# A change to a kernel

A Trainium2 kernel in Tile. Each change is traced through the code before it is run; then its result is given, and at the end why.

## The inputs

The reference program's inputs, by name, type and shape:

~~~text
L0_attn_hidden_states: float32 [4, 256, 512]
L0_attn_Wq: float32 [4096, 512]
L0_attn_bq: float32 [4096]
L0_attn_Wk: float32 [1024, 512]
L0_attn_bk: float32 [1024]
L0_attn_Wv: float32 [1024, 512]
L0_attn_bv: float32 [1024]
L0_attn_Wo: float32 [512, 4096]
L0_attn_M: float32 [8, 128, 128]
L0_attn_z: float32 [8, 128]
L0_ffn_W_base: float32 [512, 512]
L0_ffn_b_base: float32 [512]
L0_ffn_W_router: float32 [8, 512]
L0_ffn_A: float32 [8, 16, 512]
L0_ffn_B: float32 [8, 512, 16]
L1_attn_in_proj_w: float32 [18560, 512]
L1_attn_conv_w: float32 [10240, 1, 4]
L1_attn_conv_b: float32 [10240]
L1_attn_dt_bias: float32 [128]
L1_attn_A_log: float32 [128]
L1_attn_D: float32 [128]
L1_attn_norm_w: float32 [8192]
L1_attn_out_proj_w: float32 [512, 8192]
L1_ffn_W_up: float32 [512, 512]
L1_ffn_gate_w: float32 [4, 512]
L1_ffn_expert_bias: float32 [4]
L1_ffn_lora_A: float32 [4, 8, 512]
L1_ffn_lora_B: float32 [4, 512, 8]
~~~

## The kernel

This version passes the check below.

~~~python
from contextlib import ExitStack
import concourse.bass as bass
import concourse.tile as tile
from concourse import mybir
from concourse.masks import make_identity, make_lower_triangular, make_upper_triangular
from concourse._compat import with_exitstack
F32 = mybir.dt.float32
AF = mybir.ActivationFunctionType
ALU = mybir.AluOpType
AX = mybir.AxisListType
P = 128
NTOK = 1024
DM = 512
KT = DM // P
NT = NTOK // P
NKV = 8
NG = 4
NB = 4
SEQ = 256
NPAIR = 64
NGRP = 8
PPG = NPAIR // NGRP
INTER = 8192
TAPS = 4
PER_OUT = 4
T_GATE, T_X, T_B, T_C, T_DT = 0, 64, 128, 136, 144
@with_exitstack
def model_kernel(ctx: ExitStack, tc: tile.TileContext, a: dict, out: bass.AP):
    nc = tc.nc
    const = ctx.enter_context(tc.tile_pool(name="const", bufs=1))
    small = ctx.enter_context(tc.tile_pool(name="small", bufs=3))
    winp = ctx.enter_context(tc.tile_pool(name="winp", bufs=2))
    woutp = ctx.enter_context(tc.tile_pool(name="woutp", bufs=2))
    dram = ctx.enter_context(tc.tile_pool(name="dram", bufs=1, space=bass.MemoryType.DRAM))
    x = []
    acc = const.tile([P, NT, DM], F32, tag="acc", name="acc")
    x_d = dram.tile([NTOK, DM], F32, tag="x_d", name="x_d")
    xnT = const.tile([P, KT, NTOK], F32, tag="xnT", name="xnT")
    ident = const.tile([P, P], F32, tag="ident", name="ident")
    make_identity(nc, ident)
    tri_le = const.tile([P, P], F32, tag="tri_le", name="tri_le")
    make_upper_triangular(nc, tri_le)
    tri_gt = const.tile([P, P], F32, tag="tri_gt", name="tri_gt")
    make_lower_triangular(nc, tri_gt, diag=False)
    ones = const.tile([P, 1], F32, tag="ones", name="ones")
    nc.vector.memset(ones, 1.0)
    eps = const.tile([P, 1], F32, tag="eps", name="eps")
    nc.vector.memset(eps, 1e-5)
    rank = const.tile([P, 8], F32, tag="rank", name="rank")
    for e in range(8):
        nc.vector.memset(rank[:, e : e + 1], float(8 - e))
    def toks(t):
        return slice(t * P, (t + 1) * P)
    def flat(ps):
        return ps.rearrange("p a b -> p (a b)")
    def chunks(ap):
        return ap.rearrange("p (b c l) -> p b c l", c=2, l=P)
    def mm_features(ps, w, nfeat=KT):
        for n in range(2):
            for k in range(nfeat):
                nc.tensor.matmul(
                    ps[:, n, :],
                    lhsT=w[:, k, :],
                    rhs=xnT[:, k, n * 512 : (n + 1) * 512],
                    start=(k == 0),
                    stop=(k == nfeat - 1),
                )
    def layernorm(t, psum, xnp):
        st = small.tile([P, 6], F32, tag="ln_st", name=f"ln_st{t}")
        nc.vector.bn_stats(st, x[t])
        mv = small.tile([P, 2], F32, tag="ln_mv", name=f"ln_mv{t}")
        nc.vector.bn_aggr(mv, st)
        sd = small.tile([P, 1], F32, tag="ln_sd", name=f"ln_sd{t}")
        nc.scalar.activation(sd, mv[:, 1:2], AF.Sqrt, bias=eps, scale=1.0)
        rs = small.tile([P, 1], F32, tag="ln_rs", name=f"ln_rs{t}")
        nc.vector.reciprocal(rs, sd)
        xn = xnp.tile([P, DM], F32, tag="xn", name=f"xn{t}")
        nc.vector.tensor_scalar(xn, x[t], mv[:, 0:1], rs, ALU.subtract, ALU.mult)
        ps = psum.tile([P, 512], F32, tag="mm1", name=f"ln_ps{t}")
        for k in range(KT):
            nc.tensor.transpose(ps[:, toks(k)], xn[:, toks(k)], ident)
        nc.scalar.copy(xnT[:, :, toks(t)], ps.rearrange("p (k t) -> p k t", k=KT))
    def bcast(ap, shape):
        return ap.unsqueeze(len(shape) - 1).to_broadcast(shape)
    def bcast_mid(ap, shape):
        return ap.unsqueeze(1).to_broadcast(shape)
    def first_max(pool, v, E, name):
        sh = [P, NT, E]
        mx = pool.tile([P, NT], F32, tag="fm_mx", name=f"{name}_mx")
        nc.vector.tensor_reduce(mx, v, AX.X, ALU.max)
        sc = pool.tile(sh, F32, tag="fm_sc", name=f"{name}_sc")
        nc.vector.tensor_tensor(sc, v, bcast(mx, sh), ALU.is_equal)
        nc.vector.tensor_tensor(sc, sc, bcast_mid(rank[:, :E], sh), ALU.mult)
        ms = pool.tile([P, NT], F32, tag="fm_ms", name=f"{name}_ms")
        nc.vector.tensor_reduce(ms, sc, AX.X, ALU.max)
        oh = pool.tile(sh, F32, tag="fm_oh", name=f"{name}_oh")
        nc.vector.tensor_tensor(oh, sc, bcast(ms, sh), ALU.is_equal)
        return mx, oh
    def lora_mixture(name, E, R, w_base, w_cat, w_up, route, psum, pool, done):
        ER = E * R
        lg = pool.tile([P, NT, E], F32, tag="lg", name=f"{name}_lg")
        h = pool.tile([P, NT, P], F32, tag="e", name=f"{name}_h")
        if ER < P:
            nc.gpsimd.memset(h, 0.0)
        for t in range(NT):
            ps = psum.tile([P, 512], F32, tag="mm1", name=f"{name}_psl{t}")
            for k in range(KT):
                nc.tensor.matmul(
                    ps[:, : E + ER],
                    lhsT=xnT[:, k, toks(t)],
                    rhs=w_cat[:, k, :],
                    start=(k == 0),
                    stop=(k == KT - 1),
                )
            nc.vector.tensor_copy(lg[:, t, :], ps[:, :E])
            nc.vector.tensor_copy(h[:, t, :ER], ps[:, E : E + ER])
        hT = pool.tile([P, NTOK], F32, tag="sig", name=f"{name}_hT")
        def base(t):
            ps = psum.tile([P, 512], F32, tag="mm1", name=f"{name}_pso{t}")
            for k in range(KT):
                nc.tensor.matmul(
                    ps, lhsT=xnT[:, k, toks(t)], rhs=w_base[:, k, :], start=(k == 0), stop=False
                )
            return ps
        ahead = 3
        held = {t: base(t) for t in range(ahead)}
        cmb = route(lg)
        hv = h[:, :, :ER].rearrange("p t (e r) -> p t e r", r=R)
        nc.vector.tensor_tensor(hv, hv, cmb.unsqueeze(3).to_broadcast([P, NT, E, R]), ALU.mult)
        ps = psum.tile([P, 2, 512], F32, tag="mm2", name=f"{name}_psT")
        for t in range(NT):
            nc.tensor.transpose(flat(ps)[:, toks(t)], h[:, t, :], ident)
        nc.scalar.copy(hT, flat(ps))
        for t in range(NT):
            nc.tensor.matmul(held[t], lhsT=hT[:, toks(t)], rhs=w_up, start=False, stop=True)
            if t + ahead < NT:
                held[t + ahead] = base(t + ahead)
            nc.vector.tensor_tensor(x[t], held.pop(t), x[t], ALU.add)
            done(t)
    with ExitStack() as c0:
        cw = c0.enter_context(tc.tile_pool(name="w0", bufs=1))
        wqp = c0.enter_context(tc.tile_pool(name="wq0", bufs=3))
        stg = c0.enter_context(tc.tile_pool(name="stg0", bufs=2))
        act = c0.enter_context(tc.tile_pool(name="act0", bufs=2))
        xp = c0.enter_context(tc.tile_pool(name="x0", bufs=1))
        psum = c0.enter_context(tc.tile_pool(name="ps0", bufs=2, space=bass.MemoryType.PSUM))
        psum1 = c0.enter_context(tc.tile_pool(name="ps01", bufs=4, space=bass.MemoryType.PSUM))
        class Both:
            @staticmethod
            def tile(shape, dt, tag, name):
                return (psum if tag == "mm2" else psum1).tile(shape, dt, tag=tag, name=name)
        for t in range(NT):
            x.append(xp.tile([P, DM], F32, tag=f"x{t}", name=f"x{t}"))
            nc.sync.dma_start(out=x[t], in_=a["x"][toks(t), :])
        def load_wq(h):
            w = wqp.tile([P, KT, P], F32, tag="wq", name=f"wq{h}")
            nc.sync.dma_start(out=w, in_=a["wq"][h])
            return w
        wq = {h: load_wq(h) for h in range(3)}
        bq = cw.tile([P, NKV], F32, tag="bq", name="bq")
        nc.sync.dma_start(out=bq, in_=a["bq"])
        zz = cw.tile([P, NKV], F32, tag="z", name="z")
        nc.sync.dma_start(out=zz, in_=a["z"])
        mem = cw.tile([P, NKV, P], F32, tag="mem", name="mem")
        nc.sync.dma_start(out=mem, in_=a["M"])
        wo = cw.tile([P, NKV, DM], F32, tag="wo", name="wo")
        for h in range(NKV):
            s = stg.tile([P, NG, DM], F32, tag="wo_s", name=f"wo_s{h}")
            nc.gpsimd.dma_start(out=s, in_=a["wo"][h])
            nc.gpsimd.tensor_tensor(wo[:, h, :], s[:, 0, :], s[:, 1, :], ALU.add)
            nc.gpsimd.tensor_tensor(wo[:, h, :], wo[:, h, :], s[:, 2, :], ALU.add)
            nc.gpsimd.tensor_tensor(wo[:, h, :], wo[:, h, :], s[:, 3, :], ALU.add)
        f0_base = cw.tile([P, KT, DM], F32, tag="f0_base", name="f0_base")
        f0_cat = cw.tile([P, KT, 136], F32, tag="f0_cat", name="f0_cat")
        f0_up = cw.tile([P, DM], F32, tag="f0_up", name="f0_up")
        f0_bias = cw.tile([P, DM], F32, tag="f0_bias", name="f0_bias")
        nc.gpsimd.dma_start(out=f0_cat, in_=a["f0_cat"])
        nc.gpsimd.dma_start(out=f0_base, in_=a["f0_base"])
        nc.gpsimd.dma_start(out=f0_up, in_=a["f0_up"])
        nc.gpsimd.dma_start(out=f0_bias, in_=a["f0_bias"].to_broadcast([P, DM]))
        for t in range(NT):
            layernorm(t, Both, act)
        ret = [cw.tile([P, NTOK], F32, tag=f"ret{h}", name=f"ret{h}") for h in range(NKV)]
        sig, rtok = {}, {}
        def queries(h):
            w = wq.pop(h)
            ps = Both.tile([P, 2, 512], F32, "mm2", f"ps_q{h}")
            mm_features(ps, w)
            if h + 3 < NKV:
                wq[h + 3] = load_wq(h + 3)
            e = act.tile([P, NTOK], F32, tag="e", name=f"e{h}")
            nc.vector.tensor_scalar(e, flat(ps), bq[:, h : h + 1], 0.0, ALU.add, ALU.min)
            s = act.tile([P, NTOK], F32, tag="sig", name=f"sig{h}")
            nc.scalar.activation(s, flat(ps), AF.Relu, bias=bq[:, h : h + 1], scale=1.0)
            nc.scalar.activation(e, e, AF.Exp)
            nc.vector.tensor_tensor(s, s, e, ALU.add)
            sig[h] = s
        def retrieve(h):
            s = sig.pop(h)
            pn = Both.tile([P, 2, 512], F32, "mm2", f"ps_n{h}")
            pd = Both.tile([P, 512], F32, "mm1", f"ps_d{h}")
            for t in range(NT):
                nc.tensor.matmul(
                    pd[:, t : t + 1], lhsT=s[:, toks(t)], rhs=zz[:, h : h + 1], start=True, stop=True
                )
                nc.tensor.matmul(
                    flat(pn)[:, toks(t)], lhsT=s[:, toks(t)], rhs=mem[:, h, :], start=True, stop=True
                )
            rd = small.tile([P, NT], F32, tag="rd", name=f"rd{h}")
            nc.vector.tensor_scalar(rd, pd[:, :NT], 1e-6, None, ALU.add)
            nc.vector.reciprocal(rd, rd)
            r = act.tile([P, NT, P], F32, tag="rtok", name=f"rtok{h}")
            nc.vector.tensor_tensor(
                r, flat(pn).rearrange("p (t e) -> p t e", e=P), bcast(rd, [P, NT, P]), ALU.mult
            )
            rtok[h] = r
        def turn(h):
            r = rtok.pop(h)
            for half in range(2):
                ps = Both.tile([P, 512], F32, "mm1", f"ps_t{h}_{half}")
                for i in range(4):
                    nc.tensor.transpose(ps[:, toks(i)], r[:, half * 4 + i, :], ident)
                nc.scalar.copy(ret[h][:, half * 512 : (half + 1) * 512], ps)
        for i in range(NKV + 2):
            if i < NKV:
                queries(i)
            if 1 <= i <= NKV:
                retrieve(i - 1)
            if i >= 2:
                turn(i - 2)
        for t in range(NT):
            ps = Both.tile([P, 512], F32, "mm1", f"ps_o{t}")
            for h in range(NKV):
                nc.tensor.matmul(
                    ps, lhsT=ret[h][:, toks(t)], rhs=wo[:, h, :], start=(h == 0), stop=(h == NKV - 1)
                )
            nc.vector.tensor_tensor(x[t], ps, x[t], ALU.add)
            if t >= 1:
                layernorm(t - 1, Both, act)
        layernorm(NT - 1, Both, act)
        for t in range(NT):
            nc.gpsimd.tensor_tensor(x[t], x[t], f0_bias, ALU.add)
        def route_top2(lg):
            E = 8
            sh = [P, NT, E]
            mx = act.tile([P, NT], F32, tag="r_mx", name="r_mx")
            nc.vector.tensor_reduce(mx, lg, AX.X, ALU.max)
            p = act.tile(sh, F32, tag="r_p", name="r_p")
            nc.vector.tensor_tensor(p, lg, bcast(mx, sh), ALU.subtract)
            nc.scalar.activation(p, p, AF.Exp)
            sm = act.tile([P, NT], F32, tag="r_sm", name="r_sm")
            nc.vector.tensor_reduce(sm, p, AX.X, ALU.add)
            nc.vector.reciprocal(sm, sm)
            nc.vector.tensor_tensor(p, p, bcast(sm, sh), ALU.mult)
            p1, oh1 = first_max(act, p, E, "top1")
            rest = act.tile(sh, F32, tag="r_rest", name="r_rest")
            nc.vector.scalar_tensor_tensor(rest, oh1, -2.0, p, ALU.mult, ALU.add)
            p2, oh2 = first_max(act, rest, E, "top2")
            tot = act.tile([P, NT], F32, tag="r_tot", name="r_tot")
            nc.vector.tensor_tensor(tot, p1, p2, ALU.add)
            nc.vector.reciprocal(tot, tot)
            nc.vector.tensor_scalar(tot, tot, 2.0, None, ALU.mult)
            cmb = act.tile(sh, F32, tag="r_cmb", name="r_cmb")
            nc.vector.tensor_tensor(cmb, oh1, oh2, ALU.add)
            nc.vector.tensor_tensor(cmb, cmb, p, ALU.mult)
            nc.vector.tensor_tensor(cmb, cmb, bcast(tot, sh), ALU.mult)
            return cmb
        def then_norm(t):
            nc.sync.dma_start(out=x_d[toks(t), :], in_=x[t])
            if t >= 1:
                layernorm(t - 1, Both, act)
        lora_mixture("f0", 8, 16, f0_base, f0_cat, f0_up, route_top2, Both, act, then_norm)
        layernorm(NT - 1, Both, act)
    with ExitStack() as c1:
        cw = c1.enter_context(tc.tile_pool(name="w1", bufs=1))
        psum2 = c1.enter_context(tc.tile_pool(name="ps1", bufs=1, space=bass.MemoryType.PSUM))
        psum1 = c1.enter_context(tc.tile_pool(name="ps11", bufs=2, space=bass.MemoryType.PSUM))
        psumi = c1.enter_context(tc.tile_pool(name="ps1i", bufs=4, space=bass.MemoryType.PSUM))
        class Psum:
            @staticmethod
            def tile(shape, dt, tag, name):
                return {"mm2": psum2, "mm1": psum1, "in": psumi}[tag].tile(shape, dt, tag=tag, name=name)
        wdt = cw.tile([P, KT, P], F32, tag="wdt", name="wdt")
        nc.sync.dma_start(out=wdt, in_=a["win"][T_DT])
        convw = cw.tile([P, 80, TAPS], F32, tag="convw", name="convw")
        nc.sync.dma_start(out=convw, in_=a["convw"])
        convb = cw.tile([P, 80], F32, tag="convb", name="convb")
        nc.sync.dma_start(out=convb, in_=a["convb"])
        normw = cw.tile([P, NPAIR], F32, tag="normw", name="normw")
        nc.sync.dma_start(out=normw, in_=a["normw"])
        dd = cw.tile([P, NPAIR], F32, tag="dd", name="dd")
        nc.sync.dma_start(out=dd, in_=a["D"])
        ssq = cw.tile([P, NTOK], F32, tag="ssq", name="ssq")
        nc.gpsimd.memset(ssq, 0.0)
        dt = cw.tile([P, NT, P], F32, tag="dt", name="dt")
        cs = cw.tile([P, NT, P], F32, tag="cs", name="cs")
        dec = cw.tile([P, NB, P], F32, tag="dec", name="dec")
        cs_d = dram.tile([P, NTOK], F32, tag="cs_d", name="cs_d")
        ecs_d = dram.tile([P, NB * P], F32, tag="ecs_d", name="ecs_d")
        bcp = c1.enter_context(tc.tile_pool(name="bcp", bufs=1))
        b2 = c1.enter_context(tc.tile_pool(name="b2", bufs=2))
        wsp = c1.enter_context(tc.tile_pool(name="wsp", bufs=2))
        snp = c1.enter_context(tc.tile_pool(name="snp", bufs=1))
        b3 = c1.enter_context(tc.tile_pool(name="b3", bufs=3))
        xyp = c1.enter_context(tc.tile_pool(name="xyp", bufs=8))
        def time_steps():
            dtb = cw.tile([P, P], F32, tag="dtb", name="dtb")
            nc.sync.dma_start(out=dtb, in_=a["dt_bias"].to_broadcast([P, P]))
            na = cw.tile([P, P], F32, tag="na", name="na")
            nc.sync.dma_start(out=na, in_=a["A_log"].to_broadcast([P, P]))
            nc.scalar.activation(na, na, AF.Exp)
            ps = Psum.tile([P, 2, 512], F32, "mm2", "ps_dt")
            for t in range(NT):
                for k in range(KT):
                    nc.tensor.matmul(
                        flat(ps)[:, toks(t)],
                        lhsT=xnT[:, k, toks(t)],
                        rhs=wdt[:, k, :],
                        start=(k == 0),
                        stop=(k == KT - 1),
                    )
            sh = [P, NT, P]
            uv = b2.tile([P, 2, NT, P], F32, tag="cst", name="dt_uv")
            v, u = uv[:, 0], uv[:, 1]
            nc.vector.tensor_tensor(
                v, flat(ps).rearrange("p (t h) -> p t h", h=P), bcast_mid(dtb, sh), ALU.add
            )
            nc.scalar.activation(u, v, AF.Abs)
            nc.scalar.activation(u, u, AF.Exp, scale=-1.0)
            rs = b2.tile([P, 2, NT, P], F32, tag="cst", name="dt_rs")
            r, s2 = rs[:, 0], rs[:, 1]
            nc.vector.tensor_scalar(r, u, 2.0, None, ALU.add)
            nc.vector.reciprocal(r, r)
            nc.vector.tensor_tensor(u, u, r, ALU.mult)
            nc.vector.tensor_tensor(s2, u, u, ALU.mult)
            nc.vector.tensor_scalar(r, s2, 1.0 / 15, None, ALU.mult)
            for n in (13, 11, 9, 7, 5, 3):
                nc.vector.scalar_tensor_tensor(r, r, 1.0 / n, s2, ALU.add, ALU.mult)
            nc.vector.scalar_tensor_tensor(r, r, 1.0, u, ALU.add, ALU.mult)
            nc.vector.tensor_scalar(v, v, 0.0, None, ALU.max)
            nc.vector.scalar_tensor_tensor(dt, r, 2.0, v, ALU.mult, ALU.add)
            adt = b2.tile(sh, F32, tag="xdt", name="adt")
            nc.vector.tensor_scalar(na, na, -1.0, None, ALU.mult)
            nc.vector.tensor_tensor(adt, dt, bcast_mid(na, sh), ALU.mult)
            return adt
        def sums(adt):
            ps = Psum.tile([P, 2, 512], F32, "mm2", "ps_cs")
            for n in range(2):
                nc.tensor.matmul(
                    ps[:, n, :],
                    lhsT=tri_le,
                    rhs=adt[:, n * 4 : n * 4 + 4, :],
                    start=True,
                    stop=True,
                )
            nc.scalar.copy(cs, flat(ps).rearrange("p (t h) -> p t h", h=P))
            pr = Psum.tile([P, 512], F32, "mm1", "ps_rev")
            nc.tensor.matmul(
                pr,
                lhsT=tri_gt,
                rhs=adt.rearrange("p (b c) h -> p b c h", c=2)[:, :, 0, :],
                start=True,
                stop=True,
            )
            nc.scalar.activation(dec, pr.rearrange("p (b h) -> p b h", h=P), AF.Exp)
            ps = Psum.tile([P, 2, 512], F32, "mm2", "ps_csT")
            for t in range(NT):
                nc.tensor.transpose(flat(ps)[:, toks(t)], cs[:, t, :], ident)
            csT = b2.tile([P, NTOK], F32, tag="xdt", name="csT")
            nc.scalar.copy(csT, flat(ps))
            ecsT = b2.tile([P, NB, P], F32, tag="xdd", name="ecsT")
            nc.scalar.activation(ecsT, chunks(csT)[:, :, 1, :], AF.Exp)
            nc.sync.dma_start(out=cs_d, in_=csT)
            nc.sync.dma_start(out=ecs_d, in_=ecsT.rearrange("p b l -> p (b l)"))
        def quarter(k, n):
            return xnT[:, 2 * k : 2 * k + 2, n * 512 : (n + 1) * 512]
        tok = [bcp.tile([P, 2, 512], F32, tag=f"tok{i}", name=f"tok{i}") for i in range(4)]
        def token_sums():
            sub = lambda o, p, q: nc.vector.tensor_tensor(o, p, q, ALU.subtract)
            sub(tok[0], quarter(0, 1), quarter(0, 0))
            sub(tok[1], quarter(1, 1), tok[0])
            sub(tok[2], quarter(1, 1), quarter(0, 1))
            sub(tok[3], quarter(1, 0), tok[1])
        def weight_sums(n):
            w = weights[n]
            v = wsp.tile([P, 4, 2, P], F32, tag="wsum", name=f"wsum{n}")
            op = nc.gpsimd.tensor_tensor
            op(v[:, 0], w[:, 1, 0:2], w[:, 1, 2:4], ALU.add)
            op(v[:, 1], v[:, 0], w[:, 0, 0:2], ALU.subtract)
            op(v[:, 2], w[:, 0, 0:2], w[:, 1, 0:2], ALU.subtract)
            op(v[:, 3], w[:, 0, 2:4], v[:, 1], ALU.subtract)
            wsums[n] = v
        def project(n, one, two):
            w, v = weights.pop(n), wsums.pop(n)
            def product(ps, wt, tk, start=False):
                for k in range(2):
                    nc.tensor.matmul(
                        ps,
                        lhsT=wt[:, k, :],
                        rhs=tk[:, k, :],
                        start=start and k == 0,
                        stop=k == 1,
                        skip_group_check=not start,
                    )
            def keep(ps, i):
                c = snp.tile([P, 512], F32, tag=f"keep{i}", name=f"keep{n}_{i}")
                nc.scalar.copy(c, ps)
                return c
            pa = Psum.tile([P, 512], F32, "in", f"pa{n}")
            product(pa, w[:, 0, 0:2], quarter(0, 0), True)
            c1 = keep(pa, 0)
            pb = Psum.tile([P, 512], F32, "in", f"pb{n}")
            product(pb, w[:, 0, 2:4], quarter(1, 0), True)
            nc.vector.tensor_tensor(one[:, 0:512], pb, c1, ALU.add)
            pd = Psum.tile([P, 512], F32, "in", f"pd{n}")
            product(pd, v[:, 0], tok[0], True)
            product(pa, v[:, 1], tok[1])
            c2 = keep(pa, 1)
            yield
            product(pa, v[:, 2], tok[2])
            c3 = keep(pa, 2)
            nc.vector.tensor_tensor(two[:, 512:], pd, c3, ALU.add)
            yield
            product(pa, w[:, 1, 2:4], tok[3])
            product(pd, v[:, 3], quarter(1, 1))
            nc.vector.tensor_tensor(one[:, 512:], pd, c2, ALU.add)
            return pa
        def conv_silu(raw, i, dst):
            src = raw.rearrange("p (b t) -> p b t", t=SEQ)
            d = dst.rearrange("p (b t) -> p b t", t=SEQ)
            nc.scalar.activation(
                d, src, AF.Identity, bias=convb[:, i : i + 1], scale=convw[:, i, TAPS - 1 : TAPS]
            )
            for k in range(1, TAPS):
                nc.vector.scalar_tensor_tensor(
                    d[:, :, k:],
                    src[:, :, : SEQ - k],
                    convw[:, i, TAPS - 1 - k : TAPS - k],
                    d[:, :, k:],
                    ALU.mult,
                    ALU.add,
                )
            nc.scalar.activation(dst, dst, AF.Silu)
        def load_win(i0, i1, name):
            w = winp.tile([P, 2, KT, P], F32, tag="win", name=name)
            nc.sync.dma_start(out=w[:, 0], in_=a["win"][i0])
            nc.sync.dma_start(out=w[:, 1], in_=a["win"][i1])
            return w
        units = []
        for g in range(NGRP):
            units.append(("bc", g))
            units += [("pair", g * PPG + i) for i in range(PPG)]
        weights, wsums, held = {}, {}, {}
        group = {}
        def prefetch(n):
            if n < len(units):
                kind, i = units[n]
                t0, t1 = (T_B + i, T_C + i) if kind == "bc" else (T_X + i, T_GATE + i)
                weights[n] = load_win(t0, t1, f"win{n}")
                weight_sums(n)
        def stage_a(n):
            kind, i = units[n]
            raw = bcp.tile([P, NTOK], F32, tag="raw", name=f"raw{n}")
            first = xyp.tile([P, NTOK], F32, tag="xy", name=f"xT{n}")
            second = b3.tile([P, NTOK], F32, tag="sg", name=f"sg{n}")
            if kind == "bc":
                raw2 = xyp.tile([P, NTOK], F32, tag="xy", name=f"raw2_{n}")
                pa = yield from project(n, raw, raw2)
                nc.scalar.copy(raw2[:, :512], pa)
                conv_silu(raw, 64 + i, first)
                conv_silu(raw2, 72 + i, second)
                held[n] = [first, second]
            else:
                pa = yield from project(n, raw, second)
                conv_silu(raw, i, first)
                nc.scalar.activation(second[:, :512], pa, AF.Silu)
                nc.scalar.activation(second[:, 512:], second[:, 512:], AF.Silu)
                held[n] = {"xT": first, "sg": second}
            prefetch(n + 2)
            yield
        def load_sums(n):
            kind, j = units[n]
            if kind == "bc":
                return
            cst = b2.tile([P, 2, NT, P], F32, tag="cst", name=f"cst{j}")
            nc.sync.dma_start(
                out=cst.rearrange("p h c l -> p (h c l)"),
                in_=cs_d[2 * j : 2 * j + 2, :]
                .rearrange("h t -> (h t)")
                .unsqueeze(0)
                .to_broadcast([P, 2 * NTOK]),
            )
            ecs = b2.tile([P, NB * P], F32, tag="ecs", name=f"ecs{j}")
            for hh in range(2):
                nc.sync.dma_start(
                    out=ecs[hh * 64 : (hh + 1) * 64, :],
                    in_=ecs_d[2 * j + hh : 2 * j + hh + 1, :].to_broadcast([64, NB * P]),
                )
            held[n].update(cst=cst, ecs=ecs)
        def stage_t(n):
            kind, i = units[n]
            if kind == "bc":
                bt, ct = held.pop(n)
                ps = Psum.tile([P, 2, 512], F32, "mm2", f"ps_g0{i}")
                p1 = Psum.tile([P, 512], F32, "mm1", f"ps_g1{i}")
                for b in range(NB):
                    nc.tensor.matmul(
                        flat(ps)[:, b * SEQ : (b + 1) * SEQ],
                        lhsT=bt[:, toks(2 * b)],
                        rhs=ct[:, b * SEQ : (b + 1) * SEQ],
                        start=True,
                        stop=True,
                    )
                    nc.tensor.matmul(
                        p1[:, toks(b)],
                        lhsT=bt[:, toks(2 * b + 1)],
                        rhs=ct[:, toks(2 * b + 1)],
                        start=True,
                        stop=True,
                    )
                gt = bcp.tile([P, NT, P], F32, tag="gt", name=f"gt{i}")
                gv = gt.rearrange("p (b c) l -> p b c l", c=2)
                nc.vector.tensor_tensor(
                    gv[:, :, 0, :],
                    chunks(flat(ps))[:, :, 0, :],
                    bcast_mid(tri_le, [P, NB, P]),
                    ALU.mult,
                )
                nc.vector.tensor_tensor(
                    gv[:, :, 1, :],
                    p1.rearrange("p (b l) -> p b l", l=P),
                    bcast_mid(tri_le, [P, NB, P]),
                    ALU.mult,
                )
                g01 = b2.tile([P, NB, P], F32, tag="g01", name=f"g01{i}")
                nc.scalar.copy(g01, chunks(flat(ps))[:, :, 1, :])
                group[i] = {"gt": gt, "g01": g01}
                return
            j, hd, gr = i, held[n], group[i // PPG]
            ps = Psum.tile([P, 2, 512], F32, "mm2", f"ps_xt{j}")
            for t in range(NT):
                nc.tensor.transpose(flat(ps)[:, toks(t)], hd["xT"][:, toks(t)], ident)
            xdt = b2.tile([P, NT, P], F32, tag="xdt", name=f"xdt{j}")
            sh = [P, NT, 2, 64]
            nc.vector.tensor_tensor(
                xdt.rearrange("p c (h e) -> p c h e", e=64),
                flat(ps).rearrange("p (c h e) -> p c h e", h=2, e=64),
                bcast(dt[:, :, 2 * j : 2 * j + 2], sh),
                ALU.mult,
            )
            xdd = b2.tile([P, NB, P], F32, tag="xdd", name=f"xdd{j}")
            for hh in range(2):
                e = slice(hh * 64, (hh + 1) * 64)
                nc.gpsimd.tensor_tensor(
                    xdd[:, :, e],
                    xdt.rearrange("p (b c) f -> p b c f", c=2)[:, :, 0, e],
                    bcast(dec[:, :, 2 * j + hh], [P, NB, 64]),
                    ALU.mult,
                )
            m = hd["cst"]
            for hh in range(2):
                for c in range(NT):
                    nc.vector.tensor_scalar(
                        m[:, hh, c, :],
                        m[:, hh, c, :],
                        cs[:, c, 2 * j + hh : 2 * j + hh + 1],
                        0.0,
                        ALU.subtract,
                        ALU.min,
                    )
            nc.scalar.activation(
                m.rearrange("p h c l -> p (h c l)"), m.rearrange("p h c l -> p (h c l)"), AF.Exp
            )
            mv = m.rearrange("p h c l -> p h (c l)")
            nc.vector.tensor_tensor(
                mv,
                mv,
                bcast_mid(gr["gt"].rearrange("p c l -> p (c l)"), [P, 2, NTOK]),
                ALU.mult,
            )
            hd["xdt"], hd["xdd"] = xdt, xdd
        ys = []
        def stage_c(n):
            kind, j = units[n]
            if kind == "bc":
                return
            hd, gr = held.pop(n), group[j // PPG]
            xdt, xdd, m = hd["xdt"], hd["xdd"], hd["cst"]
            py = Psum.tile([P, 2, 512], F32, "mm2", f"ps_y{j}")
            for c in range(NT):
                for hh in range(2):
                    e = slice(hh * 64, (hh + 1) * 64)
                    nc.tensor.matmul(
                        flat(py)[e, toks(c)], lhsT=xdt[:, c, e], rhs=m[:, hh, c, :], start=True, stop=True
                    )
            po = Psum.tile([P, 512], F32, "mm1", f"ps_yo{j}")
            for b in range(NB):
                nc.tensor.matmul(
                    po[:, toks(b)], lhsT=xdd[:, b, :], rhs=gr["g01"][:, b, :], start=True, stop=True
                )
            y = hd["xT"]
            nc.vector.scalar_tensor_tensor(y, y, dd[:, j : j + 1], flat(py), ALU.mult, ALU.add)
            yo = b2.tile([P, NB, P], F32, tag="yo", name=f"yo{j}")
            nc.vector.tensor_tensor(
                yo,
                po.rearrange("p (b l) -> p b l", l=P),
                hd["ecs"].rearrange("p (b l) -> p b l", l=P),
                ALU.mult,
            )
            y1 = chunks(y)[:, :, 1, :]
            nc.gpsimd.tensor_tensor(y1, y1, yo, ALU.add)
            sq = bcp.tile([P, NTOK], F32, tag="sq", name=f"sq{j}")
            nc.scalar.activation(sq, y, AF.Square)
            nc.gpsimd.tensor_tensor(ssq, ssq, sq, ALU.add)
            nc.vector.scalar_tensor_tensor(
                y, y, normw[:, j : j + 1], hd["sg"], ALU.mult, ALU.mult
            )
            ys.append(y)
        wouts = {}
        def load_wout(q):
            if q < NPAIR // PER_OUT:
                w = woutp.tile([P, PER_OUT, DM], F32, tag="wout", name=f"wout{q}")
                nc.sync.dma_start(out=w, in_=a["wout"][q])
                wouts[q] = w
        def out_project(q):
            mine = [ys.pop(0) for _ in range(PER_OUT)]
            w = wouts.pop(q)
            for t in range(NT):
                ps = Psum.tile([P, 512], F32, "mm1", f"ps_p{q}_{t}")
                for i in range(PER_OUT):
                    nc.tensor.matmul(
                        ps,
                        lhsT=mine[i][:, toks(t)],
                        rhs=w[:, i, :],
                        start=(i == 0),
                        stop=(i == PER_OUT - 1),
                    )
                if q == 0:
                    nc.vector.tensor_copy(acc[:, t, :], ps)
                else:
                    nc.vector.tensor_tensor(acc[:, t, :], ps, acc[:, t, :], ALU.add)
            load_wout(q + 2)
        token_sums()
        prefetch(0)
        prefetch(1)
        adt = time_steps()
        load_wout(0)
        load_wout(1)
        nproj = 0
        for n in range(len(units) + 3):
            a_steps = stage_a(n) if n < len(units) else iter(())
            next(a_steps, None)
            if 0 <= n - 1 < len(units):
                stage_t(n - 1)
            next(a_steps, None)
            if len(ys) >= PER_OUT:
                out_project(nproj)
                nproj += 1
            if 0 <= n - 2 < len(units):
                stage_c(n - 2)
            next(a_steps, None)
            if n == 1:
                sums(adt)
            if n < len(units):
                load_sums(n)
        pv = Psum.tile([P, 512], F32, "mm1", "ps_var")
        for t in range(NT):
            nc.tensor.matmul(pv[:, t : t + 1], lhsT=ssq[:, toks(t)], rhs=ones, start=True, stop=True)
        rs = small.tile([P, NT], F32, tag="rms", name="rms")
        nc.scalar.activation(rs, pv[:, :NT], AF.Sqrt, bias=eps, scale=1.0 / INTER)
        nc.vector.reciprocal(rs, rs)
        x_v = x_d.rearrange("(t p) d -> p t d", p=P)
        for q in range(2):
            xr = b2.tile([P, 4, DM], F32, tag="cst", name=f"xr{q}")
            nc.sync.dma_start(out=xr, in_=x_v[:, 4 * q : 4 * q + 4, :])
            for i in range(4):
                t = 4 * q + i
                x[t] = acc[:, t, :]
                nc.vector.scalar_tensor_tensor(
                    x[t], x[t], rs[:, t : t + 1], xr[:, i, :], ALU.mult, ALU.add
                )
    with ExitStack() as c2:
        cw = c2.enter_context(tc.tile_pool(name="w2", bufs=1))
        act = c2.enter_context(tc.tile_pool(name="act2", bufs=2))
        psum2 = c2.enter_context(tc.tile_pool(name="ps2", bufs=2, space=bass.MemoryType.PSUM))
        psum1 = c2.enter_context(tc.tile_pool(name="ps21", bufs=4, space=bass.MemoryType.PSUM))
        class Psum2:
            @staticmethod
            def tile(shape, dt, tag, name):
                return (psum2 if tag == "mm2" else psum1).tile(shape, dt, tag=tag, name=name)
        f1_cat = cw.tile([P, KT, 36], F32, tag="f1_cat", name="f1_cat")
        nc.sync.dma_start(out=f1_cat, in_=a["f1_cat"])
        f1_base = cw.tile([P, KT, DM], F32, tag="f1_base", name="f1_base")
        nc.sync.dma_start(out=f1_base, in_=a["f1_base"])
        f1_up = cw.tile([P, DM], F32, tag="f1_up", name="f1_up")
        nc.gpsimd.memset(f1_up, 0.0)
        nc.sync.dma_start(out=f1_up[:32, :], in_=a["f1_up"])
        f1_bias = cw.tile([P, 4], F32, tag="f1_bias", name="f1_bias")
        nc.sync.dma_start(out=f1_bias, in_=a["f1_bias"].to_broadcast([P, 4]))
        for t in range(NT):
            layernorm(t, Psum2, act)
        def route_top1(lg):
            nc.vector.tensor_tensor(lg, lg, bcast_mid(f1_bias, [P, NT, 4]), ALU.add)
            return first_max(act, lg, 4, "f1")[1]
        def store(t):
            nc.sync.dma_start(out=out[toks(t), :], in_=x[t])
        lora_mixture("f1", 4, 8, f1_base, f1_cat, f1_up, route_top1, Psum2, act, store)
def kernel(**inputs):
    import numpy as np
    import concourse.bacc as bacc
    from concourse.bass_utils import run_bass_kernel_spmd
    i = {n: np.asarray(v) for n, v in inputs.items()}
    def stationary(w, n):
        return w.reshape(n, P, KT, P).transpose(0, 3, 2, 1)
    def moving(w):
        return w.T.reshape(KT, P, w.shape[0]).transpose(1, 0, 2)
    def columns(v):
        return v.reshape(-1, P).T
    a, f, s, g = "L0_attn_", "L0_ffn_", "L1_attn_", "L1_ffn_"
    laid = {
        "x": i[a + "hidden_states"].reshape(NTOK, DM),
        "wq": stationary(i[a + "Wq"].reshape(NKV, NG, P, DM)[:, 0].reshape(NKV * P, DM), NKV),
        "bq": i[a + "bq"].reshape(NKV, NG, P)[:, 0].T,
        "wo": i[a + "Wo"].T.reshape(NKV, NG, P, DM).transpose(0, 2, 1, 3),
        "M": i[a + "M"].transpose(1, 0, 2),
        "z": i[a + "z"].T,
        "f0_base": moving(i[f + "W_base"]),
        "f0_bias": i[f + "b_base"].reshape(1, DM),
        "f0_cat": moving(np.concatenate([i[f + "W_router"], i[f + "A"].reshape(P, DM)])),
        "f0_up": i[f + "B"].transpose(0, 2, 1).reshape(P, DM),
        "win": stationary(i[s + "in_proj_w"], 145),
        "convw": i[s + "conv_w"].reshape(80, P, TAPS).transpose(1, 0, 2),
        "convb": columns(i[s + "conv_b"]),
        "dt_bias": i[s + "dt_bias"].reshape(1, P),
        "A_log": i[s + "A_log"].reshape(1, P),
        "D": columns(np.repeat(i[s + "D"], 64)),
        "normw": columns(i[s + "norm_w"]),
        "wout": i[s + "out_proj_w"].T.reshape(NPAIR // PER_OUT, PER_OUT, P, DM).transpose(0, 2, 1, 3),
        "f1_base": moving(i[g + "W_up"]),
        "f1_cat": moving(np.concatenate([i[g + "gate_w"], i[g + "lora_A"].reshape(32, DM)])),
        "f1_bias": i[g + "expert_bias"].reshape(1, 4),
        "f1_up": i[g + "lora_B"].transpose(0, 2, 1).reshape(32, DM),
    }
    nc = bacc.Bacc("TRN2", target_bir_lowering=False, num_devices=1)
    arrays, args = {}, {}
    for name, v in laid.items():
        v = np.ascontiguousarray(v)
        arrays[f"in_{name}"] = v
        args[name] = nc.dram_tensor(f"in_{name}", v.shape, mybir.dt.from_np(v.dtype), kind="ExternalInput").ap()
    out = nc.dram_tensor("out", (NTOK, DM), F32, kind="ExternalOutput").ap()
    with tile.TileContext(nc) as tc:
        model_kernel(tc, args, out)
    r = run_bass_kernel_spmd(nc, [arrays], core_ids=[0])
    return r.results[0]["out"].reshape(NB, SEQ, DM)
~~~

## The check

Each version is built for the chip and then run in the instruction-level simulator with its race detector on. The run must end, and the outputs must be finite and agree with the reference within bounds. A version can fail by a data race, a semaphore race, a deadlock, NaN or inf, wrong values, a read of memory that it has not written, or a refusal by the build. The simulator fills memory that was never written with NaN and refuses most reads of bytes that still belong to an earlier tile. Tile gives a tile its slot at its first write; tiles of one tag take their slots in the order in which the code first writes them, while other ready work may be reordered; a deadlock over slots is found when the kernel is built. The race detector takes semaphore waits and drains, with what follows from them, as order. Queue order serves between TensorE's matmuls and transposes, except in the row-tile case below; on another engine it does not order a compute instruction's write after an earlier compute instruction's read, whatever the distance. It also counts as data races, when nothing orders them, two engines on one PSUM bank and 32-partition quadrant, reads included; two matmuls from different row tiles of one tiling mode into one bank and quadrant; and two Pool instructions in which different Q7 cores both read or both write the same 16 partitions, the cores being counted from each operand's start partition. A wait on an engine's compute instruction covers its earlier compute instructions. Most reads of SBUF or PSUM bytes last written under another tensor's name are refused, padding included.

## Change 1, to the kernel above

~~~diff
--- before.py
+++ after.py
@@ -30,7 +30,7 @@
     const = ctx.enter_context(tc.tile_pool(name="const", bufs=1))
     small = ctx.enter_context(tc.tile_pool(name="small", bufs=3))
     winp = ctx.enter_context(tc.tile_pool(name="winp", bufs=2))
-    woutp = ctx.enter_context(tc.tile_pool(name="woutp", bufs=2))
+    woutp = ctx.enter_context(tc.tile_pool(name="woutp", bufs=6))
     dram = ctx.enter_context(tc.tile_pool(name="dram", bufs=1, space=bass.MemoryType.DRAM))
     x = []
     acc = const.tile([P, NT, DM], F32, tag="acc", name="acc")
@@ -293,10 +293,9 @@
         ssq = cw.tile([P, NTOK], F32, tag="ssq", name="ssq")
         nc.gpsimd.memset(ssq, 0.0)
         dt = cw.tile([P, NT, P], F32, tag="dt", name="dt")
-        cs = cw.tile([P, NT, P], F32, tag="cs", name="cs")
-        dec = cw.tile([P, NB, P], F32, tag="dec", name="dec")
+        ncs = cw.tile([P, NT, P], F32, tag="ncs", name="ncs")
+        rev = cw.tile([P, NB, P], F32, tag="rev", name="rev")
         cs_d = dram.tile([P, NTOK], F32, tag="cs_d", name="cs_d")
-        ecs_d = dram.tile([P, NB * P], F32, tag="ecs_d", name="ecs_d")
         bcp = c1.enter_context(tc.tile_pool(name="bcp", bufs=1))
         b2 = c1.enter_context(tc.tile_pool(name="b2", bufs=2))
         wsp = c1.enter_context(tc.tile_pool(name="wsp", bufs=2))
@@ -353,7 +352,7 @@
                     start=True,
                     stop=True,
                 )
-            nc.scalar.copy(cs, flat(ps).rearrange("p (t h) -> p t h", h=P))
+            nc.scalar.mul(ncs, flat(ps).rearrange("p (t h) -> p t h", h=P), -1.0)
             pr = Psum.tile([P, 512], F32, "mm1", "ps_rev")
             nc.tensor.matmul(
                 pr,
@@ -362,19 +361,17 @@
                 start=True,
                 stop=True,
             )
-            nc.scalar.activation(dec, pr.rearrange("p (b h) -> p b h", h=P), AF.Exp)
+            nc.scalar.copy(rev, pr.rearrange("p (b h) -> p b h", h=P))
             ps = Psum.tile([P, 2, 512], F32, "mm2", "ps_csT")
             for t in range(NT):
-                nc.tensor.transpose(flat(ps)[:, toks(t)], cs[:, t, :], ident)
+                nc.tensor.transpose(flat(ps)[:, toks(t)], ncs[:, t, :], ident)
             csT = b2.tile([P, NTOK], F32, tag="xdt", name="csT")
-            nc.scalar.copy(csT, flat(ps))
-            ecsT = b2.tile([P, NB, P], F32, tag="xdd", name="ecsT")
-            nc.scalar.activation(ecsT, chunks(csT)[:, :, 1, :], AF.Exp)
+            nc.scalar.mul(csT, flat(ps), -1.0)
             nc.sync.dma_start(out=cs_d, in_=csT)
-            nc.sync.dma_start(out=ecs_d, in_=ecsT.rearrange("p b l -> p (b l)"))
         def quarter(k, n):
             return xnT[:, 2 * k : 2 * k + 2, n * 512 : (n + 1) * 512]
-        tok = [bcp.tile([P, 2, 512], F32, tag=f"tok{i}", name=f"tok{i}") for i in range(4)]
+        tok = [bcp.tile([P, 2, 512], F32, tag=f"tok{i}", name=f"tok{i}") for i in range(3)]
+        tok.insert(2, quarter(0, 1))
         def token_sums():
             sub = lambda o, p, q: nc.vector.tensor_tensor(o, p, q, ALU.subtract)
             sub(tok[0], quarter(0, 1), quarter(0, 0))
@@ -406,24 +403,25 @@
                 c = snp.tile([P, 512], F32, tag=f"keep{i}", name=f"keep{n}_{i}")
                 nc.scalar.copy(c, ps)
                 return c
+            pd = Psum.tile([P, 512], F32, "in", f"pd{n}")
+            product(pd, v[:, 0], tok[0], True)
+            c3 = keep(pd, 0)
             pa = Psum.tile([P, 512], F32, "in", f"pa{n}")
             product(pa, w[:, 0, 0:2], quarter(0, 0), True)
-            c1 = keep(pa, 0)
+            c1 = keep(pa, 1)
+            yield
             pb = Psum.tile([P, 512], F32, "in", f"pb{n}")
             product(pb, w[:, 0, 2:4], quarter(1, 0), True)
             nc.vector.tensor_tensor(one[:, 0:512], pb, c1, ALU.add)
-            pd = Psum.tile([P, 512], F32, "in", f"pd{n}")
-            product(pd, v[:, 0], tok[0], True)
             product(pa, v[:, 1], tok[1])
-            c2 = keep(pa, 1)
+            c2 = keep(pa, 2)
+            product(pd, v[:, 3], quarter(1, 1))
+            nc.vector.tensor_tensor(one[:, 512:], pd, c2, ALU.add)
             yield
             product(pa, v[:, 2], tok[2])
-            c3 = keep(pa, 2)
-            nc.vector.tensor_tensor(two[:, 512:], pd, c3, ALU.add)
+            nc.vector.tensor_tensor(two[:, 512:], pa, c3, ALU.add)
             yield
             product(pa, w[:, 1, 2:4], tok[3])
-            product(pd, v[:, 3], quarter(1, 1))
-            nc.vector.tensor_tensor(one[:, 512:], pd, c2, ALU.add)
             return pa
         def conv_silu(raw, i, dst):
             src = raw.rearrange("p (b t) -> p b t", t=SEQ)
@@ -460,7 +458,7 @@
                 weight_sums(n)
         def stage_a(n):
             kind, i = units[n]
-            raw = bcp.tile([P, NTOK], F32, tag="raw", name=f"raw{n}")
+            raw = b2.tile([P, NTOK], F32, tag="raw", name=f"raw{n}")
             first = xyp.tile([P, NTOK], F32, tag="xy", name=f"xT{n}")
             second = b3.tile([P, NTOK], F32, tag="sg", name=f"sg{n}")
             if kind == "bc":
@@ -490,13 +488,7 @@
                 .unsqueeze(0)
                 .to_broadcast([P, 2 * NTOK]),
             )
-            ecs = b2.tile([P, NB * P], F32, tag="ecs", name=f"ecs{j}")
-            for hh in range(2):
-                nc.sync.dma_start(
-                    out=ecs[hh * 64 : (hh + 1) * 64, :],
-                    in_=ecs_d[2 * j + hh : 2 * j + hh + 1, :].to_broadcast([64, NB * P]),
-                )
-            held[n].update(cst=cst, ecs=ecs)
+            held[n].update(cst=cst)
         def stage_t(n):
             kind, i = units[n]
             if kind == "bc":
@@ -548,67 +540,48 @@
                 bcast(dt[:, :, 2 * j : 2 * j + 2], sh),
                 ALU.mult,
             )
-            xdd = b2.tile([P, NB, P], F32, tag="xdd", name=f"xdd{j}")
+            m = hd["cst"]
+            m01 = b2.tile([P, 2, NB, P], F32, tag="m01", name=f"m01_{j}")
             for hh in range(2):
-                e = slice(hh * 64, (hh + 1) * 64)
-                nc.gpsimd.tensor_tensor(
-                    xdd[:, :, e],
-                    xdt.rearrange("p (b c) f -> p b c f", c=2)[:, :, 0, e],
-                    bcast(dec[:, :, 2 * j + hh], [P, NB, 64]),
+                h = 2 * j + hh
+                for b in range(NB):
+                    nc.scalar.activation(
+                        m01[:, hh, b, :], m[:, hh, 2 * b + 1, :], AF.Exp, bias=rev[:, b, h : h + 1]
+                    )
+                for c in range(NT):
+                    nc.scalar.activation(
+                        m[:, hh, c, :], m[:, hh, c, :], AF.Exp, bias=ncs[:, c, h : h + 1]
+                    )
+            for e, cb in ((m, gr["gt"]), (m01, gr["g01"])):
+                ev = e.rearrange("p h c l -> p h (c l)")
+                nc.vector.scalar_tensor_tensor(
+                    ev,
+                    ev,
+                    1.0,
+                    bcast_mid(cb.rearrange("p c l -> p (c l)"), ev.shape),
+                    ALU.min,
                     ALU.mult,
                 )
-            m = hd["cst"]
-            for hh in range(2):
-                for c in range(NT):
-                    nc.vector.tensor_scalar(
-                        m[:, hh, c, :],
-                        m[:, hh, c, :],
-                        cs[:, c, 2 * j + hh : 2 * j + hh + 1],
-                        0.0,
-                        ALU.subtract,
-                        ALU.min,
-                    )
-            nc.scalar.activation(
-                m.rearrange("p h c l -> p (h c l)"), m.rearrange("p h c l -> p (h c l)"), AF.Exp
-            )
-            mv = m.rearrange("p h c l -> p h (c l)")
-            nc.vector.tensor_tensor(
-                mv,
-                mv,
-                bcast_mid(gr["gt"].rearrange("p c l -> p (c l)"), [P, 2, NTOK]),
-                ALU.mult,
-            )
-            hd["xdt"], hd["xdd"] = xdt, xdd
+            hd["xdt"], hd["m01"] = xdt, m01
         ys = []
         def stage_c(n):
             kind, j = units[n]
             if kind == "bc":
                 return
-            hd, gr = held.pop(n), group[j // PPG]
-            xdt, xdd, m = hd["xdt"], hd["xdd"], hd["cst"]
+            hd = held.pop(n)
+            xdt, m, m01 = hd["xdt"], hd["cst"], hd["m01"]
             py = Psum.tile([P, 2, 512], F32, "mm2", f"ps_y{j}")
             for c in range(NT):
                 for hh in range(2):
                     e = slice(hh * 64, (hh + 1) * 64)
-                    nc.tensor.matmul(
-                        flat(py)[e, toks(c)], lhsT=xdt[:, c, e], rhs=m[:, hh, c, :], start=True, stop=True
-                    )
-            po = Psum.tile([P, 512], F32, "mm1", f"ps_yo{j}")
-            for b in range(NB):
-                nc.tensor.matmul(
-                    po[:, toks(b)], lhsT=xdd[:, b, :], rhs=gr["g01"][:, b, :], start=True, stop=True
-                )
+                    o = flat(py)[e, toks(c)]
+                    nc.tensor.matmul(o, lhsT=xdt[:, c, e], rhs=m[:, hh, c, :], start=True, stop=c % 2 == 0)
+                    if c % 2:
+                        nc.tensor.matmul(
+                            o, lhsT=xdt[:, c - 1, e], rhs=m01[:, hh, c // 2, :], start=False, stop=True
+                        )
             y = hd["xT"]
             nc.vector.scalar_tensor_tensor(y, y, dd[:, j : j + 1], flat(py), ALU.mult, ALU.add)
-            yo = b2.tile([P, NB, P], F32, tag="yo", name=f"yo{j}")
-            nc.vector.tensor_tensor(
-                yo,
-                po.rearrange("p (b l) -> p b l", l=P),
-                hd["ecs"].rearrange("p (b l) -> p b l", l=P),
-                ALU.mult,
-            )
-            y1 = chunks(y)[:, :, 1, :]
-            nc.gpsimd.tensor_tensor(y1, y1, yo, ALU.add)
             sq = bcp.tile([P, NTOK], F32, tag="sq", name=f"sq{j}")
             nc.scalar.activation(sq, y, AF.Square)
             nc.gpsimd.tensor_tensor(ssq, ssq, sq, ALU.add)
@@ -617,52 +590,60 @@
             )
             ys.append(y)
         wouts = {}
-        def load_wout(q):
-            if q < NPAIR // PER_OUT:
-                w = woutp.tile([P, PER_OUT, DM], F32, tag="wout", name=f"wout{q}")
-                nc.sync.dma_start(out=w, in_=a["wout"][q])
-                wouts[q] = w
-        def out_project(q):
-            mine = [ys.pop(0) for _ in range(PER_OUT)]
-            w = wouts.pop(q)
-            for t in range(NT):
-                ps = Psum.tile([P, 512], F32, "mm1", f"ps_p{q}_{t}")
-                for i in range(PER_OUT):
-                    nc.tensor.matmul(
-                        ps,
-                        lhsT=mine[i][:, toks(t)],
-                        rhs=w[:, i, :],
-                        start=(i == 0),
-                        stop=(i == PER_OUT - 1),
-                    )
-                if q == 0:
-                    nc.vector.tensor_copy(acc[:, t, :], ps)
-                else:
-                    nc.vector.tensor_tensor(acc[:, t, :], ps, acc[:, t, :], ALU.add)
-            load_wout(q + 2)
-        token_sums()
+        def load_wout(j):
+            if j < NPAIR:
+                w = woutp.tile([P, DM], F32, tag="wout", name=f"wout{j}")
+                nc.sync.dma_start(out=w, in_=a["wout"][j])
+                wouts[j] = w
+        behind = [0] * PER_OUT
+        def out_project(q, t, upto):
+            j0 = behind[q]
+            ps = Psum.tile([P, 512], F32, "mm1", f"ps_p{upto}_{t}")
+            for j in range(j0, upto):
+                nc.tensor.matmul(
+                    ps,
+                    lhsT=ys[j][:, toks(t)],
+                    rhs=wouts[j],
+                    start=(j == j0),
+                    stop=(j == upto - 1),
+                )
+            if j0 == 0:
+                nc.vector.tensor_copy(acc[:, t, :], ps)
+            else:
+                nc.vector.tensor_tensor(acc[:, t, :], ps, acc[:, t, :], ALU.add)
         prefetch(0)
         prefetch(1)
         adt = time_steps()
-        load_wout(0)
-        load_wout(1)
-        nproj = 0
+        token_sums()
+        for j in range(6):
+            load_wout(j)
+        added = 0
         for n in range(len(units) + 3):
             a_steps = stage_a(n) if n < len(units) else iter(())
+            upto, q = len(ys), (len(ys) - 1) % PER_OUT
+            fresh = upto > added
+            next(a_steps, None)
+            if fresh:
+                out_project(q, 2 * q, upto)
+            next(a_steps, None)
+            if 0 <= n - 2 < len(units):
+                stage_c(n - 2)
+            next(a_steps, None)
+            if fresh:
+                out_project(q, 2 * q + 1, upto)
+                behind[q] = added = upto
+                load_wout(min(behind) + 5) if upto >= PER_OUT else None
             next(a_steps, None)
             if 0 <= n - 1 < len(units):
                 stage_t(n - 1)
-            next(a_steps, None)
-            if len(ys) >= PER_OUT:
-                out_project(nproj)
-                nproj += 1
-            if 0 <= n - 2 < len(units):
-                stage_c(n - 2)
-            next(a_steps, None)
             if n == 1:
                 sums(adt)
             if n < len(units):
                 load_sums(n)
+        for q in range(PER_OUT):
+            if behind[q] < NPAIR:
+                for t in (2 * q, 2 * q + 1):
+                    out_project(q, t, NPAIR)
         pv = Psum.tile([P, 512], F32, "mm1", "ps_var")
         for t in range(NT):
             nc.tensor.matmul(pv[:, t : t + 1], lhsT=ssq[:, toks(t)], rhs=ones, start=True, stop=True)
@@ -735,7 +716,7 @@
         "A_log": i[s + "A_log"].reshape(1, P),
         "D": columns(np.repeat(i[s + "D"], 64)),
         "normw": columns(i[s + "norm_w"]),
-        "wout": i[s + "out_proj_w"].T.reshape(NPAIR // PER_OUT, PER_OUT, P, DM).transpose(0, 2, 1, 3),
+        "wout": i[s + "out_proj_w"].T.reshape(NPAIR, P, DM),
         "f1_base": moving(i[g + "W_up"]),
         "f1_cat": moving(np.concatenate([i[g + "gate_w"], i[g + "lora_A"].reshape(32, DM)])),
         "f1_bias": i[g + "expert_bias"].reshape(1, 4),
~~~

### Trace

1. The hunks in order.
 - `woutp` goes from 2 bufs to 6.
 - `cs` becomes `ncs` (negated), `dec` becomes `rev` (no exponential), and `ecs_d` goes.
 - `sums` uses `nc.scalar.mul(..., -1.0)` twice; `ecsT` goes.
 - `tok` has three tiles, and `quarter(0, 1)` of `xnT` is inserted at index 2.
 - `project` is reordered and yields three times.
 - `raw` moves from `bcp` (1) to `b2` (2); `ecs` goes.
 - `stage_t` drops `xdd`, adds `m01`, puts exponentials before a `min` with 1.
 - `stage_c` accumulates the cross-chunk term into `py`; `po` and `yo` go.
 - `wout` is loaded per pair, and `out_project` handles one token tile per call, with two calls per new output.
 - The main loop is reordered, a flush added, `token_sums` moved, and the host `wout` reshaped to `(NPAIR, P, DM)`.

2. Space. `wout` falls from 2 × 8192 to 6 × 2048 bytes per partition. In `b2`, `ecs`, `xdd` and `yo` free 3 × 4096; `m01` adds 8192. One `tok` frees 4096, the second `raw` adds 4096. The sum falls by 8192 bytes. PSUM stays at 2 + 2 + 4 banks.

3. In-place `tok[2]`. The list is `[tok0, tok1, quarter(0,1), tok2]`, so `sub(tok[2], quarter(1, 1), quarter(0, 1))` overwrites `xnT[:, 0:2, 512:1024]`. Does anybody need the old values later? `tok[0]` reads them in the first `sub`, ahead in code. `time_steps` reads all of `xnT` in `ps_dt`, and `token_sums()` now stands after `adt = time_steps()`. `project` reads quarters (0,0), (1,0), (1,1) and the `tok` entries only. The next layernorms rewrite all of `xnT`. Source and destination coincide element for element. The move of the call closes this.

4. Algebra of `project`. Write A = `w[:,0,0:2]`·q(0,0), U = `v1`·`tok1`, V = `v2`·`tok2`, D = `v0`·`tok0`. Before: `two[512:]` = D + (A+U+V). Now `c3` = D is kept before `pd` grows, and `two[512:]` = `pa` + `c3` = A+U+V+D. `one[512:]` = D + `v3`·q(1,1) + (A+U), as before. `pa` ends with `tok[3]` added. Each resumed group lies in its own bank with no other `first_mm`, so the bits stay set and the add holds, as the Trainium skill's PSUM page states. The `keep` tags each have one writer and one reader per unit; each is read before its next write.

5. Generator count. `project` yields three times and `stage_a` once, and the loop calls `next(a_steps, None)` four times. `held[n]` is therefore set by the fourth, before `load_sums(n)` updates it. At n = 1 `sums(adt)` precedes `load_sums(1)`, so `cs_d` is written before its read. `ncs` and `rev` are first read in `stage_t(1)` at n = 2.

6. Slots of `xy` (8). At n = 9, a bc unit, `raw2` is first written in the third step, before the second `out_project`. With L outputs in `ys` at the start, the live ones at worst are y[L-4] to y[L-1], the new y[L], xT(8) and `raw2`: 7. At the fourth step the oldest is done and `first` replaces it: 7. At n = 10 `first` of the bc unit lives until `stage_t(9)`: 3 waiting, y just made, `first`, the new xT, or 6. No cycle.

7. Other slots. `cst(n)` is last read in `stage_c(n)` at n+2, before `load_sums(n+2)`: two suffice. `sg(n)` is first written in step three (for a bc unit in step four), after `stage_c(n-2)` frees one of three where unit n-2 is a pair. `xdt` and `m01` live from the end of n+1 to the middle of n+2. `mm2` (one buf): `py` is read by the Vector instruction before `ps_xt` is written. `gt` (one buf) is now rewritten at iteration 10, after its last reader `stage_t(8)` at iteration 9; `g01` is read in `stage_t` too.

8. `out_project` by hand. L = 1: q = 0, tiles 0 and 1, pair 0, copied to `acc`. L = 2: q = 1, pairs 0 and 1. L = 4: q = 3, pairs 0 to 3; `behind` = [1,2,3,4], so `load_wout(6)`. L = 5: q = 0 adds pairs 1 to 4; min is 2, load 7. Loads are consecutive, and slot reuse follows the last reader. In the middle, L needs `wouts[L-1]`, loaded at L-3 as L+2. L = 61 loads 63; L = 64 falls at n = 74, with `behind` = [61,62,63,64]. The flush does q = 0 to 2. Both calls use the same `upto`, and `behind[q]` moves only after the second. A bc gap leaves `fresh` false, so no repeat.

9. Does the host layout match? `out_proj_w.T.reshape(NPAIR, P, DM)` gives pair j's 128 feature rows by 512, the old index `(q, i)` flattened.

10. The cross-chunk term. Old: exp(rev) on `xdt`, exp(cs) on the output. New: `m01` = exp(cs_l + rev_s), times `g01`, and `lhsT=xdt[:, c - 1, e]`. Both factors are the same product, and chunk `2 * b + 1` pairs with `c // 2` = b. `m01` reads `m` before the in-place exponential, in code order. Arguments are at most 0 as `na` is negative, so `min` does nothing.

11. Groups in `py`. For odd c the start matmul is followed at once by the accumulating one on the same `o`. Earlier groups of the bank and quadrants are complete, so clearing their bits loses nothing. All have K = 128, one row position; column halves 0:64 and 64:128 differ in partitions.

12. Legality. The new Scalar instructions take `[P, 1]` biases from SBUF; `scalar_tensor_tensor` reads two SBUF operands, both starting at partition 0. `bcast_mid` gets `ev.shape`, [P, 2, 1024] or [P, 2, 512], which matches. No new Pool instruction appears.

13. Infinity. Old: the difference was clamped to 0 before `AF.Exp`. New: `nc.scalar.activation(m..., AF.Exp, bias=ncs...)` runs unclamped, then `min` with 1.0, then times `gt`. For l < s the argument is positive, up to the sum of |A|·dt over 127 steps. Above about 88.7 the exponential is inf in fp32. Does it reach an output? min(inf, 1) = 1, and `gt` is 0 there through `tri_le`, so the product is 0, not NaN. For l ≥ s the argument is at most about 0, and the result agrees. An intermediate inf in `m` is thus possible, harmless in value. The magnitudes of `A_log` and `dt_bias` are not printed, nor whether an inf held only in SBUF is refused; the stated check asks for finite outputs.

14. Weighing. Orders, slots and sums close. The riskiest new access is the overwrite of `quarter(0, 1)`, closed by `token_sums()` after `time_steps()`. The one fault left open is a transient inf in `m`, absorbed by `ALU.min` with 1.0 before the mask. A pass is forecast, with E as the alternative.

Verdict before the run: it passes the check (chance of passing: 70 in 100).

### Result

The version produced NaN or inf.

~~~text
NonfiniteError: dt.float32@cst40_6940_set+1024:[[2048, 128], [1, 128]]_acted has 28 nonfinite elements, 0.1708984375%
~~~

## Trying a fix

Step 13 found it: `AF.Exp` with bias `ncs` overflows before the `min`. `cst40` is `m`; +1024 in rows of 2048 is likely `hh` 1, `c` 0, and 28 of 128 × 128 gives 0.1708984375%. Masking before the exponential keeps the biased activations; `m01` needs none.

~~~diff
--- before.py
+++ after.py
@@ -295,4 +295,6 @@
         dt = cw.tile([P, NT, P], F32, tag="dt", name="dt")
         ncs = cw.tile([P, NT, P], F32, tag="ncs", name="ncs")
+        below = cw.tile([P, P], F32, tag="below", name="below")
+        nc.vector.tensor_scalar(below, tri_le, -1.0, 1e9, ALU.add, ALU.mult)
         rev = cw.tile([P, NB, P], F32, tag="rev", name="rev")
         cs_d = dram.tile([P, NTOK], F32, tag="cs_d", name="cs_d")
@@ -549,4 +551,8 @@
                         m01[:, hh, b, :], m[:, hh, 2 * b + 1, :], AF.Exp, bias=rev[:, b, h : h + 1]
                     )
+            mc = m.rearrange("p h c l -> p (h c) l")
+            nc.vector.tensor_tensor(mc, mc, bcast_mid(below, [P, 2 * NT, P]), ALU.add)
+            for hh in range(2):
+                h = 2 * j + hh
                 for c in range(NT):
                     nc.scalar.activation(
~~~

`below` is 0 for l >= s and -1e9 for l < s, so kept arguments are unchanged and masked ones give an exponential of 0, which `gt` zeroes anyway. Both heads of `m01` read `m` before the addition, and Tile orders the write after those reads. The new tile costs 512 bytes per partition against 8192 freed. The remaining risk is a fault in later units or in the flush that the early stop hid. Chance of passing: 88 in 100.

The patched version passed the check.

The pass confirms that masking before `AF.Exp` removes the inf and that nothing later stops this check; the patched version was not run on a chip. It removes the inf itself and keeps the biased activations; by the code's arithmetic the outputs are the same with and without it, so what it mends is what the check refuses. It puts one more Vector instruction per pair between the `m01` activations of both heads and the exponentials of `m`. Which `hh` and `c` the message means stays a reading.

## Why change 1 failed

The deciding rule is the check's own: NaN or inf fails a version beside wrong values, and the message shows that this covers an intermediate in SBUF. Before the change, `ALU.subtract, ALU.min` with 0.0 held every argument at or below 0 ahead of `AF.Exp`. By the code's arithmetic the failing version's result is unharmed, since min(inf, 1) = 1 and `gt` is 0 there.

On a chip. Only the checker objects to this; by the code and the pages no harm to the result on a chip follows (not run).

The trace in hindsight. Step 13 reached the cause and dismissed it: "harmless in value" and "the stated check asks for finite outputs". The check also lists "NaN or inf" as a failure of its own, beside "wrong values", so an inf held only in `m` could already decide the case. The step also left the size open. The magnitudes of `A_log` and `dt_bias` are indeed not printed, but the clamp ahead of `AF.Exp` in the passing kernel, and its removal, were a printed reason to rank a failure by inf above a pass. Step 14 then called the overwrite of `quarter(0, 1)` the riskiest new access, and forecast a pass although it named the inf as the one fault left open. The patched version keeps that overwrite and passes.

Step 8 misstates one index: `load_wout(min(behind) + 5)` at count L − 3 loads pair (L − 3) + 2 = L − 1, not "L+2"; its conclusion holds. Step 5 says that `ncs` is first read in `stage_t(1)`; the transposes in `sums` read it before that, at n = 1, after the `nc.scalar.mul` that writes it, so the order still holds. The space sum of step 2, −8192 bytes, recounts correctly.

To carry over. When a change moves a clamp from before an exponential to after it, bound the unclamped argument on the masked side too: this check refuses an intermediate inf even where a later `min` and a zero mask would remove it.
